# A change to a kernel

A Trainium2 kernel in raw Bass. Each change is traced through the code before it is run; then its result is given, and at the end why.

## The inputs

From the reference program:

~~~python
kernel_name = 'mk_adj_preln_d2_adj_r2_13f6dd'
~~~

The reference program's inputs, by name, type and shape:

~~~text
x: float32 [2048, 512]
adj: float32 [2048, 2048]
L0_gnn_adj_scaling_factor: float32 []
L0_gnn_weight: float32 [512, 512]
L0_gnn_wgt_alpha: float32 []
L0_gnn_act_alpha: float32 []
L0_gnn_act_alpha2: float32 []
~~~

## The kernel

This version passes the check below. Parts that the changes do not touch are left out, as marked.

~~~python
import numpy as np
import concourse.bass as bass
from concourse import mybir
from contextlib import ExitStack
P = 128
N = 2048
D = 512
T = N // P
KD = D // P
W = N // 2
# ... lines 11 to 29 stand in the diff
    ds = bass.ds
    ctx = ExitStack()
    with ctx:
        def sb(name, cols, dt=f32):
            return ctx.enter_context(nc.sbuf_tensor(name, [P, cols], dt))
        def pb(name, cols, dt=f32):
            return ctx.enter_context(nc.psum_tensor(name, [P, cols], dt))
        def sem(name):
            return ctx.enter_context(nc.semaphore(name))
        at = sb("at", T * PAIR, f16)
        feat = sb("feat", T * D)
        featp = feat[:, :].bitcast(f16)
        small = sb("small", T * D, f16)
        a_in = sb("a_in", 4 * W)
        zp = a_in[:, :].bitcast(f16)
# ... lines 45 to 51 stand in the diff
        scal = sb("scal", 4)
# ... lines 53 to 59 stand in the diff
        pause = sb("pause", 1)
        var = sb("var", 2 * T)
        inv = sb("inv", 2 * T)
        nt1 = sb("nt1", 2 * T)
        nt2 = sb("nt2", 2 * T)
        rowsum = sb("rowsum", UNITS)
        mask = sb("mask", T)
        rd = sb("rd", T)
        shift = sb("shift", T)
        cz = sb("cz", T)
        wstat = sb("wstat", 4)
        colp = sb("colp", UNITS * B)
        late_shift = sb("late_shift", T)
        cols = sb("cols", T)
        def late(tile, off, cols, dt):
            v = at[:, tile * PAIR + off:tile * PAIR + off + cols * (2 if dt == f32 else 1)]
            return v.bitcast(f32) if dt == f32 else v
        w_raw = late(14, 0, KD * D, f32)
        w_int = late(13, 0, KD * D, f16)
        hq = [late(13, 2048 + 1024 * k, 2 * D, f16) for k in range(2)]
        xq = [late(12, 2048 * k, 2 * D, f32) for k in range(2)]
        sq = [late(11, 2048 * k, 2 * D, f32) for k in range(2)]
        hT = [late(10, 1024 * k, 2 * D, f16) for k in range(2)]
        ps_a = pb("ps_a", 2 * D)
        ps_b = pb("ps_b", 2 * D)
        ps_p = pb("ps_p", 2 * D)
        ps_h = pb("ps_h", D)
        ps_m = pb("ps_m", D)
# ... lines 88 to 99 stand in the diff
            return ps_p[:, (r % 2) * D:(r % 2 + 1) * D]
        scal_in = sem("scal_in")
# ... lines 102 to 114 stand in the diff
        wst_ps = sem("wst_ps")
        w_scaled = sem("w_scaled")
        w_ready = sem("w_ready")
# ... lines 118 to 131 stand in the diff
        athi = sem("athi")
        atlo = sem("atlo")
        prod_done = sem("prod_done")
# ... lines 135 to 137 left out
        late_ready = sem("late_ready")
# ... lines 139 to 141 left out
        slo = sem("slo")
# ... lines 143 to 149 left out
        x_tiles = x.rearrange("(t p) d -> p t d", p=P)
        out_tiles = out.rearrange("(t p) d -> p t d", p=P)
# ... lines 152 to 169 stand in the diff
            return split[:, (2 * k + lo) * W:(2 * k + lo + 1) * W]
        def at_half(r, lo, h):
            return at[:, r * PAIR + lo * N + h * W:r * PAIR + lo * N + (h + 1) * W]
        def at_block(r, lo, j):
            return at[:, ds(r * PAIR + lo * N + j * P, P)]
        def at_across(h, lo, j):
            return at4[:, B * h:B * (h + 1), lo, j * P:(j + 1) * P]
        def g_part(t, lo):
            return featp[:, ds(t * 2 * D + lo * D, D)]
        def z_part(j, lo):
            if j < B:
# ... lines 181 to 195 stand in the diff
                  .then_inc(arr_sem(u), 16)
            def rows_again(u):
                sp.wait_ge(turned, before(u) + 1)
                sp.wait_ge(rs_done, before(u) + 1)
                rows(u)
            def store_x1(t):
                sp.wait_ge(x1_ready, t + 1)
# ... lines 203 to 227 stand in the diff
            for k in range(4):
                for t in range(4 * k, 4 * k + 4):
                    sp.wait_ge(x1_stored[t], 16)
                sp.dma_start(feat3[:, 4 * k:4 * k + 4, :], out_tiles[:, 4 * k:4 * k + 4, :]).then_inc(x1_back[k], 16)
            for t in range(T):
                sp.wait_ge(y_out, t + 1)
                sp.dma_start(out_tiles[:, t:t + 1, :], feat3[:, t:t + 1, :]).then_inc(out_stored, 16)
            sp.wait_ge(out_stored, 16 * T)
        @block.gpsimd
        def _(pool):
            nc.gpsimd.memset(mean_of[:, :], 1.0 / P).then_inc(consts, 1)
            nc.gpsimd.memset(ident32[:, :], 0.0).then_inc(consts, 1)
            pool.wait_ge(consts, 2)
            nc.gpsimd.affine_select(out=ident32[:, :], in_=ident32[:, :], compare_op=ALU.not_equal, fill=1.0,
# ... lines 242 to 274 stand in the diff
                  .then_inc(athi, 1)
            def normalise(n):
                if 2 * n in GROUPS:
                    act.wait_ge(shift_ready, GROUPS.index(2 * n) + 1)
                if n >= 2:
                    act.wait_ge(hq_ready, n - 1)
                for t in (2 * n, 2 * n + 1):
                    last = nc.scalar.activation(xq[n % 2][:, (t % 2) * D:(t % 2 + 1) * D], feat[:, t * D:(t + 1) * D],
                                                ACT.Relu, bias=shift[:, t:t + 1], scale=rd[:, t:t + 1])
                last.then_inc(xn_ready, 1)
# ... lines 285 to 350 stand in the diff
                act.wait_ge(x1_stored[t], 16)
                act.wait_ge(gt_ready, t + 1)
# ... lines 353 to 360 stand in the diff
                    act.wait_ge(half_used, used(v - 2))
                nc.scalar.activation(part(v % 2, 0), sum_in(v), ACT.Copy).then_inc(shi, 1)
# ... lines 363 to 389 stand in the diff
                z_hi(t)
        @block.vector
        def _(dve):
            count = [0]
            def link(ins, fill=None):
                ins.then_inc(chain, 1)
                count[0] += 1
# ... lines 397 to 412 stand in the diff
                if t % 2 == 0:
                    dve.wait_ge(x_in[t // 2], 16)
                return nc.vector.bn_stats(stats(t), feat[:, t * D:(t + 1) * D])
            def aggr(n, fill=None):
                for t in (2 * n, 2 * n + 1):
                    last = nc.vector.bn_aggr(mv[:, 2 * t:2 * t + 2], stats(t))
# ... lines 419 to 457 stand in the diff
                                               at_half(u // 2, 0, u % 2), ALU.mult, ALU.subtract).then_inc(atlo, 1)
            for k in range(KD):
                if k % 2 == 0:
                    dve.wait_ge(w_in[k // 2], 16)
                last = nc.vector.bn_stats(st[:, 6 * k:6 * k + 6], w_raw[:, k * D:(k + 1) * D])
            link(last)
            nc.vector.bn_aggr(wstat[:, 0:2], st[:, 0:6 * KD]).then_inc(wst_ready, 1)
            bn(0)
            dve.wait_ge(wst_ready, 1)
            dve.wait_ge(wst_ps, 1)
            link(nc.vector.tensor_tensor(wstat[:, 2:3], wstat[:, 0:1], ps_m[:, 0:1], ALU.subtract))
            nc.vector.scalar_tensor_tensor(wstat[:, 3:4], wstat[:, 2:3], wstat[:, 2:3], wstat[:, 1:2],
# ... lines 470 to 532 stand in the diff
                nc.vector.scalar_tensor_tensor(xr, l0_bank(r), c_out, xr, ALU.mult, ALU.add).then_inc(x1_ready, 1)
# ... lines 534 to 554 stand in the diff
                link(nc.vector.scalar_tensor_tensor(rd[:, a:b], inv[:, T + a:T + b], SG, inv[:, a:b],
# ... lines 556 to 579 stand in the diff
                                        ALU.subtract).then_inc(g_ready, 1)
            def sum_unit(v):
# ... lines 582 to 588 stand in the diff
                    link(last)
                    diag = u[:, (j % B) * P:(j % B + 1) * P]
                    last = nc.vector.scalar_tensor_tensor(diag, ident[:, :], 2 * SA, diag, ALU.mult, ALU.add)
                last.then_inc(sum_ready, 1)
            def sum_lo(v):
                dve.wait_ge(shi, v + 1)
                nc.vector.tensor_tensor(part(v % 2, 1), sum_in(v), part(v % 2, 0), ALU.subtract).then_inc(slo, 1)
            def z_lo(t):
# ... lines 597 to 630 stand in the diff
                    sum_unit(v + 1)
                sum_lo(v)
            for t in range(B, T):
                z_lo(t)
            for t in range(T):
# ... lines 636 to 638 left out
                nc.vector.scalar_tensor_tensor(xr, BANK[t % 2], 1.0 / (SA * SZ), xr, ALU.mult, ALU.add)\
                  .then_inc(y_out, 1)
        @block.tensor
        def _(pe):
            pe.wait_ge(consts, 4)
            for n, col in enumerate((0, 3)):
                pe.wait_ge(wst_ready, n + 1)
                nc.tensor.matmul(ps_m[:, n:n + 1], mean_of[:, :], wstat[:, col:col + 1], start=True, stop=True)\
# ... lines 647 to 673 stand in the diff
                last.then_inc(hT_ps, 1)
            def turn(u):
# ... lines 676 to 683 stand in the diff
                last.then_inc(turned, 1)
            def layer0(r, js):
                if js[0] == 0:
                    if 2 <= r < 14:
                        pe.wait_ge(x1_ready, r - 1)
                    pe.wait_ge(atlo, 2 * r + 2)
                for j in js:
                    if r == 0 and j % 2 == 0:
                        pe.wait_ge(sq_ready, j // 2 + 1)
                    for lo in range(2):
                        last = nc.tensor.matmul(l0_bank(r), at_block(r, lo, j), small[:, j * D:(j + 1) * D],
# ... lines 695 to 752 stand in the diff
                                pe.wait_ge(atlo, UNITS)
                            if t >= 4:
# ... lines 755 to 757 left out
                    for lo, g_lo in ((0, 0), (0, 1), (1, 0)):
                        last = nc.tensor.matmul(BANK[t], part(k, lo)[:, t * P:(t + 1) * P], g_part(j, g_lo),
                                                start=(first and lo + g_lo == 0), stop=False)
                last.then_inc(half_used, 1)
            def second_last(h, k, j, v):
                pe.wait_ge(slo, v + 1)
                if h == 0:
                    pe.wait_ge(g_ready, j + 1)
                for t in range(B):
# ... lines 767 to 769 left out
                    last.then_inc(z_ps, 1)
# ... lines 771 to 781 left out
            def third(c, n, first):
                t = 2 * c + n
                if first:
                    pe.wait_ge(z_ready, B + n + 1)
# ... lines 786 to 793 left out
                last.then_inc(y_done, 1)
# ... lines 795 to 816 left out
~~~

## The check

Each version is built for the chip and then run in the instruction-level simulator with its race detector on. The run must end, and the outputs must be finite and agree with the reference within bounds. A version can fail by a data race, a semaphore race, a deadlock, NaN or inf, wrong values, a read of memory that it has not written, or a refusal by the build. The simulator fills memory that was never written with NaN and refuses most reads of bytes that still belong to an earlier tile.

## Change 1, to the kernel above

~~~diff
--- before.py
+++ after.py
@@ -11,19 +11,18 @@
 B = W // P
 UNITS = 2 * T
 PAIR = 2 * N
-RING = 6
-EARLY = 6
-AHEAD = 14
+RING = 4
+AHEAD = 12
 ACT_LEVELS = 2 ** 4 - 1
 WGT_LEVELS = 2 ** 3 - 1
 SA = 256.0
 SG = 256.0
 SZ = 32.0
-GROUPS = (0, 2, 6, 10, T)
-LATE_GROUPS = (0, 13, 15, T)
+GROUPS = (0, 2, 4, 8, 12, T)
+LATE_GROUPS = (0, 13, T)
+LATE_SUMS = (0, 1, 2, 3)
 MAGIC = 1.5 * 2.0 ** 23
 EPS = 1e-5
-ACT_COPIES = 4
 def gnn_kernel(nc, x, adj, adj_scale, weight, wgt_alpha, act_alpha, act_alpha2, out):
     f32, f16 = mybir.dt.float32, mybir.dt.float16
     ALU, ACT, AXIS = mybir.AluOpType, mybir.ActivationFunctionType, mybir.AxisListType
@@ -45,7 +44,6 @@
         split = sb("split", 2 * 2 * W, f16)
         splitf = split[:, :].bitcast(f32)
         tmp = sb("tmp", 2 * D)
-        junk = tmp[:, 0:D].bitcast(f16)
         ident = sb("ident", P, f16)
         ident32 = sb("ident32", P)
         mean_of = sb("mean_of", P)
@@ -53,7 +51,7 @@
         rec = sb("rec", 4)
         cst = sb("cst", 8)
         c_act, c_sup, c_out, c_wgt = cst[:, 0:1], cst[:, 1:2], cst[:, 2:3], cst[:, 3:4]
-        pos_magic, b_wgt = cst[:, 4:5], cst[:, 5:6]
+        b_wgt = cst[:, 4:5]
         st = sb("st", 8 * 6)
         mv = sb("mv", T * 2)
         mv3 = mv[:, :].rearrange("p (t two) -> p t two", two=2)
@@ -88,12 +86,12 @@
         BANK = [ps_a[:, 0:D], ps_a[:, D:2 * D], ps_b[:, 0:D], ps_b[:, D:2 * D], ps_h[:, :], ps_m[:, :],
                 ps_p[:, 0:D], ps_p[:, D:2 * D]]
         def turn_bank(u):
-            return ps_a if u < EARLY or u % 2 == 0 else ps_b
+            return ps_p if u < 2 else ps_b if u % 2 == 0 else ps_a
         def turn_before(u):
-            return u if u <= EARLY else u - 1
+            return 0 if u in (0, 2) else u - 1 if u > 3 else 1 if u == 1 else 0
         hT_ps_bank = [ps_h[:, :].bitcast(f16), ps_m[:, :].bitcast(f16)]
-        def sup_bank(t):
-            return ps_b[:, (t % 2) * D:(t % 2 + 1) * D]
+        def sup_banks(m):
+            return ps_b if m % 2 == 0 else ps_a
         def l0_bank(r):
             if r >= 14:
                 return (ps_h, ps_m)[r - 14][:, :]
@@ -102,13 +100,13 @@
         w_in = [sem("w_in0"), sem("w_in1")]
         x_in = [sem(f"x_in{n}") for n in range(T // 2)]
         a_arr = [sem(f"a_arr{k}") for k in range(AHEAD)]
+        s_pre = [sem(f"s_pre{k}") for k in range(2)]
         s_arr = [sem(f"s_arr{k}") for k in range(4)]
         x1_stored = [sem(f"x1_stored{t}") for t in range(T)]
         x1_back = [sem(f"x1_back{k}") for k in range(4)]
         out_stored = sem("out_stored")
         consts = sem("consts")
         chain = sem("chain")
-        magic_set = sem("magic_set")
         var_ready = sem("var_ready")
         sd_ready = sem("sd_ready")
         wst_ready = sem("wst_ready")
@@ -118,14 +116,12 @@
         c_wgt_ready = sem("c_wgt_ready")
         shift_ready = sem("shift_ready")
         xn_ready = sem("xn_ready")
-        xq_ready = sem("xq_ready")
         hq_ready = sem("hq_ready")
         hT_ps = sem("hT_ps")
         hT_ready = sem("hT_ready")
-        hT_moved = sem("hT_moved")
         sup_ps = sem("sup_ps")
         sup_out = sem("sup_out")
-        sup_clamped = sem("sup_clamped")
+        sup_rounded = sem("sup_rounded")
         sq_ready = sem("sq_ready")
         turned = sem("turned")
         rs_done = sem("rs_done")
@@ -152,18 +148,22 @@
         feat3 = feat[:, :].rearrange("p (t d) -> p t d", d=D)
         at4 = at[:, :].rearrange("p (r two i) -> p r two i", two=2, i=N)
         def unit_in(u):
-            if EARLY <= u < AHEAD:
-                tile = (15, 9, 8, 7)[(u - EARLY) // 2]
-                return late(tile, u % 2 * 2 * W, W, f32)
-            k = u % RING if u < EARLY else (u - AHEAD) % RING
-            return a_in[:, k * W:(k + 1) * W] if k < 4 else splitf[:, (k - 4) * W:(k - 3) * W]
+            if RING <= u < AHEAD:
+                return late((9, 8, 7, 15)[(u - RING) // 2], u % 2 * 2 * W, W, f32)
+            return a_in[:, (u % RING) * W:(u % RING + 1) * W]
         def before(u):
             return u - AHEAD if u < AHEAD + RING else u - RING
-        SLOT = (2, 3, 0, 1)
-        LAST_USER = [max(u for u in range(AHEAD, UNITS) if (u - AHEAD) % RING == k) for k in SLOT]
         def sum_in(v):
-            k = SLOT[v % 4]
+            if v == 0:
+                return splitf[:, W:2 * W]
+            if v == 1:
+                return tmp[:, :]
+            k = (v - 2) % 4
             return a_in[:, k * W:(k + 1) * W]
+        def sum_arrival(v):
+            return s_pre[v] if v < 2 else s_arr[(v - 2) % 4]
+        def sum_arrivals(v):
+            return 16 if v < 2 else 16 * ((v - 2) // 4 + 1)
         def used(v):
             return v - v // T + 1
         def part(k, lo):
@@ -181,15 +181,14 @@
                 return small[:, (2 * j + lo) * D:(2 * j + lo + 1) * D]
             return zp[:, (2 * (j - B) + lo) * D:(2 * (j - B) + lo + 1) * D]
         def arr_sem(u):
-            return a_arr[u] if u < AHEAD else a_arr[(u - AHEAD) % RING]
+            return a_arr[u] if u < AHEAD else a_arr[u % RING]
+        TURNS = {r: [2 * r + 4, 2 * r + 5] for r in range(4, T - 2)}
+        TURNS.update({1: [4, 5, 6], 2: [7, 8], 3: [9, 10, 11]})
         def arrivals(u):
             return 16 if u < AHEAD else 16 * ((u - AHEAD) // RING + 2)
         @block.sync
         def _(sp):
-            for h in range(2):
-                sp.dma_start(w_raw[:, 2 * h * D:2 * (h + 1) * D].rearrange("p (k d) -> p k d", d=D),
-                             weight.rearrange("(k p) d -> p k d", p=P)[:, 2 * h:2 * h + 2, :]).then_inc(w_in[h], 16)
-            for n in range(T // 2):
+            def load_x(n):
                 sp.dma_start(feat3[:, 2 * n:2 * n + 2, :], x_tiles[:, 2 * n:2 * n + 2, :]).then_inc(x_in[n], 16)
             def rows(u):
                 sp.dma_start(unit_in(u), adj[(u // 2) * P:(u // 2 + 1) * P, (u % 2) * W:(u % 2 + 1) * W])\
@@ -203,25 +202,34 @@
                 sp.dma_start(out_tiles[:, t:t + 1, :], feat3[:, t:t + 1, :]).then_inc(x1_stored[t], 16)
             def sums(v):
                 h, j = v // T, v % T
-                sp.dma_start(sum_in(v), adj[j * P:(j + 1) * P, h * W:(h + 1) * W]).then_inc(s_arr[v % 4], 16)
-            def first_sums(v, last_user):
-                sp.wait_ge(turned, last_user + 1)
-                sp.wait_ge(rs_done, last_user + 1)
-                sums(v)
-            for u in range(AHEAD):
+                sp.dma_start(sum_in(v), adj[j * P:(j + 1) * P, h * W:(h + 1) * W]).then_inc(sum_arrival(v), 16)
+            for h in range(2):
+                sp.dma_start(w_raw[:, 2 * h * D:2 * (h + 1) * D].rearrange("p (k d) -> p k d", d=D),
+                             weight.rearrange("(k p) d -> p k d", p=P)[:, 2 * h:2 * h + 2, :]).then_inc(w_in[h], 16)
+            for n in range(4):
+                load_x(n)
+            rows(0)
+            rows(1)
+            for n in range(4, T // 2):
+                load_x(n)
+            for u in range(2, AHEAD):
                 rows(u)
+            sums(0)
+            sums(1)
             for u in range(AHEAD, UNITS):
                 rows_again(u)
-                if u % 2 and u >= 17:
-                    store_x1((u - 17) // 2)
-            for t in range(8, 12):
-                store_x1(t)
-            for v in range(4):
-                first_sums(v, LAST_USER[v])
+                if u % 2 and u >= 13:
+                    store_x1((u - 13) // 2)
+            store_x1(10)
+            for v in range(2, 6):
+                sp.wait_ge(turned, UNITS - 6 + v + 1)
+                sp.wait_ge(rs_done, UNITS - 6 + v + 1)
+                sums(v)
+            store_x1(11)
             store_x1(12)
-            for v in range(4, UNITS):
-                if v in (4, 5, 6):
-                    store_x1(v + 9)
+            for v in range(6, UNITS):
+                if v in (6, 7, 8):
+                    store_x1(v + 7)
                 sp.wait_ge(slo, v - 3)
                 sums(v)
             sp.wait_ge(z_ps, 2 * B)
@@ -242,33 +250,21 @@
                                     base=0, pattern=[[-1, P]], channel_multiplier=1).then_inc(consts, 1)
             pool.wait_ge(consts, 3)
             nc.gpsimd.tensor_copy(ident[:, :], ident32[:, :]).then_inc(consts, 1)
-            def rows_out(n):
-                pool.wait_ge(xq_ready, n + 1)
-                if n >= 2:
-                    pool.wait_ge(hT_ps, n - 1)
-                nc.gpsimd.tensor_scalar(hq[n % 2], xq[n % 2], -MAGIC, 1.0, ALU.add, ALU.mult).then_inc(hq_ready, 1)
-            def support_out(m):
-                pool.wait_ge(sup_clamped, m + 1)
-                nc.gpsimd.tensor_scalar(small[:, 2 * m * D:2 * (m + 1) * D], sq[m % 2], -MAGIC, 1.0,
-                                        ALU.add, ALU.mult).then_inc(sq_ready, 1)
-            for n in range(T // 2):
-                rows_out(n)
-                if n >= 3:
-                    support_out(n - 3)
-            for m in range(T // 2 - 3, T // 2):
-                support_out(m)
         @block.scalar
         def _(act):
-            for n, v in enumerate((adj_scale, wgt_alpha, act_alpha, act_alpha2)):
+            for n, v in ((2, act_alpha), (1, wgt_alpha), (3, act_alpha2), (0, adj_scale)):
                 act.dma_start(scal[:, n:n + 1], v.partition_broadcast(P)).then_inc(scal_in, 16)
             def root(n, a, b):
                 act.wait_ge(var_ready, n)
                 nc.scalar.activation(nt1[:, a:b], var[:, a:b], ACT.Sqrt).then_inc(sd_ready, 1)
+            def group_root(g):
+                root(g + 1, GROUPS[g] + (g > 0), GROUPS[g + 1] + 1)
+            def late_sqrt(g):
+                root(6 + g, 0 if g == 0 else T + LATE_GROUPS[g], T + LATE_GROUPS[g + 1])
             def row_sum(u):
                 act.wait_ge(arr_sem(u), arrivals(u))
-                if u:
-                    act.wait_ge(rs_done, u)
-                nc.scalar.activation(junk, unit_in(u), ACT.Copy, accum_out=rowsum[:, u:u + 1]).then_inc(rs_done, 1)
+                act.wait_ge(turned, u + 1)
+                nc.scalar.activation(unit_in(u), unit_in(u), ACT.Copy, accum_out=rowsum[:, u:u + 1]).then_inc(rs_done, 1)
             def hi_turned(u):
                 act.wait_ge(turned, u + 1)
                 nc.scalar.activation(at_half(u // 2, 0, u % 2), turn_bank(u)[:, :], ACT.Copy, scale=SA)\
@@ -285,66 +281,23 @@
             def copy_transposes(m):
                 act.wait_ge(hT_ps, m + 1)
                 if m >= 2:
-                    act.wait_ge(sup_ps, 2 * (m - 1))
-                nc.scalar.activation(hT[m % 2], hT_ps_bank[m % 2], ACT.Copy).then_inc(hT_ready, 1)
+                    act.wait_ge(sup_ps, m - 1)
+                nc.scalar.activation(hT[m % 2], hT_ps_bank[m % 2], ACT.Relu, scale=-1.0).then_inc(hT_ready, 1)
             def scale_support(m):
-                for t in (2 * m, 2 * m + 1):
-                    act.wait_ge(sup_ps, t + 1)
-                    if m >= 2:
-                        act.wait_ge(sq_ready, m - 1)
-                    nc.scalar.activation(sq[m % 2][:, (t % 2) * D:(t % 2 + 1) * D], sup_bank(t), ACT.Identity,
-                                         bias=pos_magic, scale=c_sup).then_inc(sup_out, 1)
-            def group_root(g):
-                root(g + 1, GROUPS[g] + (g > 0), GROUPS[g + 1] + 1)
-            act.wait_ge(magic_set, 1)
-            group_root(0)
-            normalise(0)
-            act.wait_ge(c_wgt_ready, 1)
-            for h in range(2):
+                act.wait_ge(sup_ps, m + 1)
+                if m >= 2:
+                    act.wait_ge(sup_rounded, m - 1)
+                nc.scalar.activation(sq[m % 2], sup_banks(m)[:, :], ACT.Relu, scale=c_sup).then_inc(sup_out, 1)
+            def scale_weights(h):
+                act.wait_ge(c_wgt_ready, 1)
                 half = w_raw[:, 2 * h * D:2 * (h + 1) * D]
                 nc.scalar.activation(half, half, ACT.Identity, bias=b_wgt, scale=c_wgt).then_inc(w_scaled, 1)
-                if h == 0:
-                    group_root(1)
-            copy_transposes(0)
-            normalise(1)
-            normalise(2)
-            group_root(2)
-            copy_transposes(1)
-            scale_support(0)
-            normalise(3)
-            hi_turned(0)
-            copy_transposes(2)
-            scale_support(1)
-            normalise(4)
-            group_root(3)
-            hi_turned(1)
-            copy_transposes(3)
-            scale_support(2)
-            normalise(5)
-            hi_turned(2)
-            scale_support(3)
-            normalise(6)
-            hi_turned(3)
-            scale_support(4)
-            normalise(7)
-            hi_turned(4)
-            scale_support(5)
-            hi_turned(5)
-            scale_support(6)
-            scale_support(7)
-            for u in range(EARLY, UNITS):
-                if u < 2 * EARLY:
-                    row_sum(2 * (u - EARLY))
-                    row_sum(2 * (u - EARLY) + 1)
-                else:
-                    row_sum(u)
-                hi_turned(u)
-            def late_root(g):
-                root(5 + g, 0 if g == 0 else T + LATE_GROUPS[g], T + LATE_GROUPS[g + 1])
             def g_tile(t):
-                act.wait_ge(late_ready, 1 + (t >= LATE_GROUPS[1]) + (t >= LATE_GROUPS[2]))
+                act.wait_ge(late_ready, 1 + (t >= LATE_GROUPS[1]))
                 if t >= 2:
                     act.wait_ge(g_ready, t - 1)
+                else:
+                    act.wait_ge(slo, 2)
                 nc.scalar.activation(tmp[:, (t % 2) * D:(t % 2 + 1) * D], feat[:, t * D:(t + 1) * D], ACT.Relu,
                                      bias=late_shift[:, t:t + 1], scale=rd[:, t:t + 1]).then_inc(gt_ready, 1)
             def g_hi(t):
@@ -353,8 +306,6 @@
                 nc.scalar.activation(g_part(t, 0), tmp[:, (t % 2) * D:(t % 2 + 1) * D], ACT.Copy).then_inc(ghi, 1)
             def sum_hi(v):
                 act.wait_ge(sum_ready, v + 1)
-                if v == 0:
-                    act.wait_ge(turned, UNITS)
                 if v >= 2 and (v - 2) % T == T - 1:
                     act.wait_ge(z_ps, B * ((v - 2) // T + 1))
                 elif v >= 2:
@@ -363,27 +314,60 @@
             def z_hi(t):
                 act.wait_ge(z_ps, t + 1)
                 nc.scalar.activation(z_part(t, 0), BANK[t % B], ACT.Copy, scale=cz[:, t:t + 1]).then_inc(zhi, 1)
-            late_root(0)
+            group_root(0)
+            normalise(0)
+            scale_weights(0)
+            group_root(1)
+            scale_weights(1)
+            normalise(1)
+            copy_transposes(0)
+            group_root(2)
+            copy_transposes(1)
+            normalise(2)
+            scale_support(0)
+            hi_turned(0)
+            normalise(3)
+            copy_transposes(2)
+            group_root(3)
+            scale_support(1)
+            hi_turned(1)
+            copy_transposes(3)
+            for n in range(4, T // 2):
+                if n == 5:
+                    group_root(4)
+                normalise(n)
+                scale_support(n - 2)
+                copy_transposes(n)
+            scale_support(T // 2 - 2)
+            scale_support(T // 2 - 1)
+            hi_turned(2)
+            hi_turned(3)
+            for u in range(4, UNITS):
+                hi_turned(u)
+                if u < 8:
+                    row_sum(2 * u - 8)
+                    row_sum(2 * u - 7)
+                else:
+                    row_sum(u)
+                if u == 22:
+                    sum_hi(0)
+                if u == 26:
+                    sum_hi(1)
+            late_sqrt(0)
             g_tile(0)
-            sum_hi(0)
             g_hi(0)
             g_tile(1)
-            sum_hi(1)
             g_hi(1)
-            late_root(1)
-            g_tile(2)
-            g_hi(2)
-            late_root(2)
+            late_sqrt(1)
             for v in range(2, T):
-                if v + 1 < T:
-                    g_tile(v + 1)
+                g_tile(v)
                 sum_hi(v)
-                if v + 1 < T:
-                    g_hi(v + 1)
+                g_hi(v)
             sum_hi(T)
+            for t in range(B - 1):
+                z_hi(t)
             sum_hi(T + 1)
-            for t in range(B):
-                z_hi(t)
+            z_hi(B - 1)
             for v in range(T + 2, UNITS):
                 sum_hi(v)
             for t in range(B, T):
@@ -397,16 +381,13 @@
                 if fill:
                     fill()
                 dve.wait_ge(chain, count[0])
-            def newton(n, a, b, fill=()):
-                fill = list(fill) + [None] * (5 - len(fill))
-                s = (lambda t: t[:, a:b])
+            def rsqrt(n, s, fill=()):
+                fill = list(fill) + [None] * (4 - len(fill))
                 dve.wait_ge(sd_ready, n)
                 link(nc.vector.reciprocal(s(inv), s(nt1)), fill[0])
                 link(nc.vector.tensor_tensor(s(nt2), s(inv), s(inv), ALU.mult), fill[1])
                 link(nc.vector.tensor_tensor(s(nt2), s(nt2), s(var), ALU.mult), fill[2])
                 link(nc.vector.tensor_scalar(s(nt2), s(nt2), -0.5, 1.5, ALU.mult, ALU.add), fill[3])
-                link(nc.vector.tensor_tensor(s(inv), s(inv), s(nt2), ALU.mult), fill[4])
-            nc.vector.memset(pos_magic, MAGIC).then_inc(magic_set, 1)
             def stats(t):
                 return st[:, 24 + 6 * (t % 4):30 + 6 * (t % 4)]
             def bn(t):
@@ -419,39 +400,46 @@
                 link(last, fill)
             def group_var(a, b):
                 nc.vector.tensor_scalar(var[:, a + 1:b + 1], mv3[:, a:b, 1], EPS, None, ALU.add).then_inc(var_ready, 1)
-            def group_scale(n, a, b, fill=()):
+            def group_scale(n, fill=()):
+                a, b = GROUPS[n], GROUPS[n + 1]
                 skip = 1 if a else 0
-                newton(n, a + skip, b + 1, fill[:5])
-                link(nc.vector.tensor_scalar(rd[:, a:b], inv[:, a + 1:b + 1], c_act, None, ALU.mult),
-                     fill[5] if len(fill) > 5 else None)
-                nc.vector.scalar_tensor_tensor(shift[:, a:b], mv3[:, a:b, 0], -1.0, rd[:, a:b],
-                                               ALU.mult, ALU.mult).then_inc(shift_ready, 1)
+                fill = list(fill) + [None] * (6 - len(fill))
+                rsqrt(n + 1, lambda t: t[:, a + skip:b + 1], fill[:4])
+                link(nc.vector.scalar_tensor_tensor(rd[:, a:b], inv[:, a + 1:b + 1], c_act, nt2[:, a + 1:b + 1],
+                                                    ALU.mult, ALU.mult), fill[4])
+                link(nc.vector.scalar_tensor_tensor(shift[:, a:b], mv3[:, a:b, 0], -1.0, rd[:, a:b],
+                                                    ALU.mult, ALU.mult), fill[5])
+                nc.vector.tensor_scalar(shift[:, a:b], shift[:, a:b], float(ACT_LEVELS), None, ALU.add)\
+                  .then_inc(shift_ready, 1)
             def quantise(n):
                 dve.wait_ge(xn_ready, n + 1)
-                nc.vector.tensor_scalar(xq[n % 2], xq[n % 2], float(ACT_LEVELS), MAGIC, ALU.min, ALU.add)\
-                  .then_inc(xq_ready, 1)
-            def copy_transposes(m):
-                dve.wait_ge(hT_ps, m + 1)
-                dve.wait_ge(sup_ps, 2 * (m - 1))
-                nc.vector.tensor_copy(hT[m % 2], hT_ps_bank[m % 2]).then_inc(hT_moved, 1)
+                if n >= 2:
+                    dve.wait_ge(hT_ps, n - 1)
+                nc.vector.tensor_scalar(hq[n % 2], xq[n % 2], -(MAGIC + ACT_LEVELS), MAGIC, ALU.add, ALU.add)\
+                  .then_inc(hq_ready, 1)
+            def round_support(m):
+                dve.wait_ge(sup_out, m + 1)
+                nc.vector.tensor_scalar(small[:, 2 * m * D:2 * (m + 1) * D], sq[m % 2], MAGIC, -MAGIC,
+                                        ALU.add, ALU.add).then_inc(sup_rounded, 1)
             def clip_support(m):
-                dve.wait_ge(sup_out, 2 * m + 2)
-                nc.vector.tensor_scalar(sq[m % 2], sq[m % 2], MAGIC, MAGIC + ACT_LEVELS, ALU.max, ALU.min)\
-                  .then_inc(sup_clamped, 1)
+                dve.wait_ge(sup_rounded, m + 1)
+                both = small[:, 2 * m * D:2 * (m + 1) * D]
+                nc.vector.tensor_scalar(both, both, float(ACT_LEVELS), None, ALU.min).then_inc(sq_ready, 1)
             def round_weights(h):
-                half = w_raw[:, 2 * h * D:2 * (h + 1) * D]
                 dve.wait_ge(w_scaled, h + 1)
-                return nc.vector.tensor_scalar(half, half, MAGIC, MAGIC + WGT_LEVELS, ALU.add, ALU.min)
+                return nc.vector.tensor_scalar(w_int[:, 2 * h * D:2 * (h + 1) * D], w_raw[:, 2 * h * D:2 * (h + 1) * D],
+                                               MAGIC, -MAGIC, ALU.add, ALU.add)
             def weights_out(h):
-                nc.vector.tensor_scalar(w_int[:, 2 * h * D:2 * (h + 1) * D], w_raw[:, 2 * h * D:2 * (h + 1) * D],
-                                        MAGIC - WGT_LEVELS, -MAGIC, ALU.max, ALU.add).then_inc(w_ready, 1)
+                half = w_int[:, 2 * h * D:2 * (h + 1) * D]
+                nc.vector.tensor_scalar(half, half, float(WGT_LEVELS), float(-WGT_LEVELS), ALU.min, ALU.max)\
+                  .then_inc(w_ready, 1)
             def column_sum(u):
                 dve.wait_ge(athi, u + 1)
                 nc.vector.tensor_reduce(colp[:, u * B:(u + 1) * B],
                                         turn_bank(u)[:, :].rearrange("p (b i) -> p b i", i=P), AXIS.X, ALU.add)
             def column_sum_late(u):
                 both = at4[:, u // 2, :, (u % 2) * W:(u % 2 + 1) * W].rearrange("p two (b i) -> p b two i", i=P)
-                nc.vector.tensor_reduce(colp[:, u * B:(u + 1) * B], both, AXIS.XY, ALU.add)
+                return nc.vector.tensor_reduce(colp[:, u * B:(u + 1) * B], both, AXIS.XY, ALU.add)
             def lo_turned(u):
                 dve.wait_ge(athi, u + 1)
                 nc.vector.scalar_tensor_tensor(at_half(u // 2, 1, u % 2), turn_bank(u)[:, :], SA,
@@ -470,63 +458,71 @@
                                            ALU.mult, ALU.add).then_inc(wst_ready, 1)
             link(bn(1))
             aggr(0)
+            dve.wait_ge(scal_in, 64)
+            nc.vector.reciprocal(rec[:, :], scal[:, :])
             dve.wait_ge(wst_ps, 2)
             nc.vector.tensor_scalar(var[:, 0:1], ps_m[:, 1:2], float(D * D) / float(D * D - 1), None, ALU.mult)
             group_var(GROUPS[0], GROUPS[1])
-            dve.wait_ge(scal_in, 64)
-            link(nc.vector.reciprocal(rec[:, :], scal[:, :]), lambda: bn(2))
             def scales():
-                nc.vector.tensor_scalar(c_act, rec[:, 2:3], float(ACT_LEVELS), None, ALU.mult)
+                nc.vector.tensor_scalar(c_act, rec[:, 2:3], -float(ACT_LEVELS), None, ALU.mult)
                 nc.vector.tensor_scalar(c_sup, scal[:, 2:3], scal[:, 1:2], 1.0 / WGT_LEVELS, ALU.mult, ALU.mult)
+            def more_scales():
                 nc.vector.tensor_scalar(c_out, rec[:, 0:1], scal[:, 0:1], scal[:, 3:4], ALU.mult, ALU.mult)
-            def more_scales():
+            def weights_scale():
+                link(nc.vector.tensor_tensor(inv[:, 0:1], inv[:, 0:1], nt2[:, 0:1], ALU.mult))
+                link(nc.vector.tensor_scalar(c_wgt, inv[:, 0:1], rec[:, 1:2], float(WGT_LEVELS), ALU.mult, ALU.mult))
+                nc.vector.tensor_scalar(b_wgt, ps_m[:, 0:1], c_wgt, -1.0, ALU.mult, ALU.mult).then_inc(c_wgt_ready, 1)
+            def last_scales():
                 nc.vector.tensor_scalar(c_sup, c_sup, rec[:, 3:4], None, ALU.mult)
                 nc.vector.tensor_scalar(c_out, c_out, 1.0 / (ACT_LEVELS * SA), None, ALU.mult)
-            def weights_scale():
-                nc.vector.tensor_scalar(c_wgt, inv[:, 0:1], rec[:, 1:2], float(WGT_LEVELS), ALU.mult, ALU.mult)
-            group_scale(1, GROUPS[0], GROUPS[1], [scales, None, more_scales, None, None, weights_scale])
+            group_scale(0, [scales, more_scales])
+            weights_scale()
+            last_scales()
+            bn(2)
             link(bn(3))
-            nc.vector.tensor_scalar(b_wgt, ps_m[:, 0:1], c_wgt, -1.0, ALU.mult, ALU.mult).then_inc(c_wgt_ready, 1)
-            aggr(1, lambda: bn(4))
-            link(bn(5))
+            aggr(1)
+            group_var(GROUPS[1], GROUPS[2])
+            bn(4)
+            quantise(0)
+            group_scale(1)
+            link(round_weights(0), lambda: bn(5))
+            weights_out(0)
+            link(round_weights(1), lambda: bn(6))
+            weights_out(1)
             aggr(2)
-            group_var(GROUPS[1], GROUPS[2])
-            quantise(0)
-            group_scale(2, GROUPS[1], GROUPS[2], [lambda: round_weights(0), lambda: round_weights(1)])
-            weights_out(0)
-            weights_out(1)
-            bn(6)
             link(bn(7))
+            aggr(3)
+            group_var(GROUPS[2], GROUPS[3])
             quantise(1)
-            aggr(3, lambda: bn(8))
-            link(bn(9))
-            aggr(4)
-            group_var(GROUPS[2], GROUPS[3])
+            group_scale(2, [lambda: bn(8), None, lambda: bn(9)])
+            aggr(4, lambda: bn(10))
+            link(bn(11))
+            aggr(5)
+            group_var(GROUPS[3], GROUPS[4])
             quantise(2)
-            group_scale(3, GROUPS[2], GROUPS[3], [lambda: bn(10), None, lambda: bn(11)])
-            clip_support(0)
-            aggr(5, lambda: bn(12))
-            link(bn(13))
+            round_support(0)
+            lo_turned(0)
+            group_scale(3, [lambda: clip_support(0), None, lambda: bn(12)])
             quantise(3)
-            aggr(6, lambda: bn(14))
+            link(bn(13), lambda: round_support(1))
+            aggr(6, lambda: clip_support(1))
+            lo_turned(1)
+            bn(14)
             link(bn(15))
             aggr(7)
-            group_var(GROUPS[3], GROUPS[4])
-            lo_turned(0)
-            clip_support(1)
+            group_var(GROUPS[4], GROUPS[5])
             quantise(4)
-            group_scale(4, GROUPS[3], GROUPS[4])
-            lo_turned(1)
-            for n in range(ACT_COPIES + 1, T // 2):
-                clip_support(n - 3)
+            round_support(2)
+            group_scale(4, [lambda: clip_support(2)])
+            for n in range(5, T // 2):
                 quantise(n)
-                copy_transposes(n - 1)
-                lo_turned(n - 3)
-            copy_transposes(T // 2 - 1)
-            clip_support(5)
-            lo_turned(5)
-            clip_support(6)
-            clip_support(7)
+                round_support(n - 2)
+                clip_support(n - 2)
+            for m in range(T // 2 - 2, T // 2):
+                round_support(m)
+                clip_support(m)
+            lo_turned(2)
+            lo_turned(3)
             def x1_tile(r):
                 dve.wait_ge(prod_done, r + 1)
                 xr = feat[:, r * D:(r + 1) * D]
@@ -534,21 +530,18 @@
                 dve.wait_ge(x1_ready, r + 1)
                 link(nc.vector.bn_stats(stats(r), xr))
                 nc.vector.bn_aggr(mv[:, 2 * r:2 * r + 2], stats(r))
-            for r in range(12):
-                column_sum(2 * r + EARLY)
-                lo_turned(2 * r + EARLY)
-                x1_tile(r)
-                if r < EARLY:
-                    column_sum_late(r)
-                column_sum(2 * r + EARLY + 1)
-                lo_turned(2 * r + EARLY + 1)
+            def turned_out(u):
+                column_sum(u)
+                lo_turned(u)
             def late_var(g):
                 a, b = LATE_GROUPS[g], LATE_GROUPS[g + 1]
                 link(nc.vector.memset(pause[:, :], 0.0))
                 nc.vector.tensor_scalar(var[:, T + a:T + b], mv3[:, a:b, 1], EPS, None, ALU.add).then_inc(var_ready, 1)
             def late_scale(g):
                 a, b = LATE_GROUPS[g], LATE_GROUPS[g + 1]
-                newton(5 + g, 0 if g == 0 else T + a, T + b)
+                first = 0 if g == 0 else T + a
+                rsqrt(6 + g, lambda t: t[:, first:T + b])
+                link(nc.vector.tensor_tensor(inv[:, first:T + b], inv[:, first:T + b], nt2[:, first:T + b], ALU.mult))
                 if g == 0:
                     link(nc.vector.tensor_tensor(inv[:, 0:T], inv[:, 0:T], mask[:, :], ALU.mult))
                     nc.vector.tensor_scalar(cz[:, :], inv[:, 0:T], 0.5 * SZ / (SA * SG), None, ALU.mult)
@@ -556,24 +549,6 @@
                                                     ALU.mult, ALU.mult))
                 nc.vector.scalar_tensor_tensor(late_shift[:, a:b], mv3[:, a:b, 0], -1.0, rd[:, a:b],
                                                ALU.mult, ALU.mult).then_inc(late_ready, 1)
-            link(nc.vector.memset(pause[:, :], 0.0))
-            link(nc.vector.tensor_scalar(colp[:, 0:EARLY * B], colp[:, 0:EARLY * B], 1.0 / SA, None, ALU.mult))
-            column_sum(30)
-            lo_turned(30)
-            x1_tile(12)
-            column_sum(31)
-            lo_turned(31)
-            rs3 = rowsum[:, :].rearrange("p (t two) -> p t two", two=2)
-            link(nc.vector.memset(pause[:, :], 0.0))
-            nc.vector.tensor_reduce(cols[:, :], colp[:, :].rearrange("p (r t) -> p t r", t=T), AXIS.X, ALU.add)
-            dve.wait_ge(rs_done, UNITS)
-            link(nc.vector.tensor_tensor(nt2[:, 0:T], rs3[:, :, 0], rs3[:, :, 1], ALU.add))
-            link(nc.vector.tensor_tensor(nt2[:, 0:T], nt2[:, 0:T], cols[:, :], ALU.add))
-            link(nc.vector.tensor_scalar(nt2[:, 0:T], nt2[:, 0:T], 0.5, 1.0, ALU.mult, ALU.add))
-            link(nc.vector.tensor_scalar(mask[:, :], nt2[:, 0:T], 0.0, None, ALU.is_gt))
-            nc.vector.tensor_scalar(var[:, 0:T], nt2[:, 0:T], 1e-30, None, ALU.max)
-            late_var(0)
-            late_scale(0)
             def g_low(t):
                 dve.wait_ge(ghi, t + 1)
                 nc.vector.tensor_tensor(g_part(t, 1), tmp[:, (t % 2) * D:(t % 2 + 1) * D], g_part(t, 0),
@@ -582,7 +557,7 @@
                 h, j = v // T, v % T
                 u = sum_in(v)
                 u3 = u.rearrange("p (t i) -> p t i", i=P)
-                dve.wait_ge(s_arr[v % 4], 16 * (v // 4 + 1))
+                dve.wait_ge(sum_arrival(v), sum_arrivals(v))
                 link(nc.vector.scalar_tensor_tensor(u3, u3, SA, at_across(h, 0, j), ALU.mult, ALU.add))
                 last = nc.vector.tensor_tensor(u3, u3, at_across(h, 1, j), ALU.add)
                 if j // B == h:
@@ -597,34 +572,58 @@
                 dve.wait_ge(zhi, t + 1)
                 nc.vector.scalar_tensor_tensor(z_part(t, 1), BANK[t % B], cz[:, t:t + 1], z_part(t, 0),
                                                ALU.mult, ALU.subtract).then_inc(z_ready, 1)
-            sum_unit(0)
+            for r in range(1, 14):
+                now = TURNS[r]
+                turned_out(now[0])
+                x1_tile(r - 1)
+                for u in now[1:]:
+                    turned_out(u)
+                if r - 4 in LATE_SUMS:
+                    column_sum_late(r - 4)
+                if r == 8:
+                    sum_unit(0)
+                if r == 9:
+                    sum_lo(0)
+                if r == 10:
+                    sum_unit(1)
+                if r == 11:
+                    sum_lo(1)
+            a, b = LATE_SUMS[0] * B, (LATE_SUMS[-1] + 1) * B
+            link(nc.vector.memset(pause[:, :], 0.0))
+            link(nc.vector.tensor_scalar(colp[:, a:b], colp[:, a:b], 1.0 / SA, None, ALU.mult))
+            nc.vector.tensor_reduce(cols[:, :], colp[:, :].rearrange("p (r t) -> p t r", t=T), AXIS.X, ALU.add)
+            rs3 = rowsum[:, :].rearrange("p (t two) -> p t two", two=2)
+            dve.wait_ge(rs_done, UNITS)
+            link(nc.vector.tensor_tensor(nt2[:, 0:T], rs3[:, :, 0], rs3[:, :, 1], ALU.add))
+            link(nc.vector.tensor_tensor(nt2[:, 0:T], nt2[:, 0:T], cols[:, :], ALU.add))
+            link(nc.vector.tensor_scalar(nt2[:, 0:T], nt2[:, 0:T], 0.5, 1.0, ALU.mult, ALU.add))
+            link(nc.vector.tensor_scalar(mask[:, :], nt2[:, 0:T], 0.0, None, ALU.is_gt))
+            nc.vector.tensor_scalar(var[:, 0:T], nt2[:, 0:T], 1e-30, None, ALU.max)
+            late_var(0)
+            late_scale(0)
             x1_tile(13)
-            sum_lo(0)
             g_low(0)
-            sum_unit(1)
+            sum_unit(2)
+            g_low(1)
             x1_tile(14)
+            sum_unit(3)
+            x1_tile(15)
             late_var(1)
-            sum_lo(1)
-            g_low(1)
             late_scale(1)
-            sum_unit(2)
-            x1_tile(15)
-            late_var(2)
+            sum_lo(2)
             g_low(2)
-            late_scale(2)
-            sum_lo(2)
-            g_low(3)
             for v in range(3, T):
-                sum_unit(v)
+                if v + 1 < T:
+                    sum_unit(v + 1)
                 sum_lo(v)
-                if v + 1 < T:
-                    g_low(v + 1)
+                g_low(v)
             sum_unit(T)
             sum_unit(T + 1)
             sum_lo(T)
+            for t in range(B - 1):
+                z_lo(t)
             sum_lo(T + 1)
-            for t in range(B):
-                z_lo(t)
+            z_lo(B - 1)
             sum_unit(T + 2)
             for v in range(T + 2, UNITS):
                 if v + 1 < UNITS:
@@ -647,27 +646,23 @@
                   .then_inc(wst_ps, 1)
             def keep_warm(products):
                 for _ in range(products):
-                    nc.tensor.matmul(ps_p[:, D:D + P], mean_of[:, :], mean_of[:, :], start=True, stop=True)
-            def wait_copied(m):
-                if m < ACT_COPIES:
-                    pe.wait_ge(hT_ready, m + 1)
-                else:
-                    pe.wait_ge(hT_moved, m - ACT_COPIES + 1)
+                    nc.tensor.matmul(ps_a[:, D:D + P], mean_of[:, :], mean_of[:, :], start=True, stop=True)
             def support(m):
-                wait_copied(m)
-                for t in (2 * m, 2 * m + 1):
-                    if t >= 2:
-                        pe.wait_ge(sup_out, t - 1)
+                pe.wait_ge(hT_ready, m + 1)
+                if m >= 2:
+                    pe.wait_ge(sup_out, m - 1)
+                for t in range(2):
                     for k in range(KD):
-                        last = nc.tensor.matmul(sup_bank(t), hT[m % 2][:, ((t % 2) * KD + k) * P:((t % 2) * KD + k + 1) * P],
+                        last = nc.tensor.matmul(sup_banks(m)[:, t * D:(t + 1) * D],
+                                                hT[m % 2][:, (t * KD + k) * P:(t * KD + k + 1) * P],
                                                 w_int[:, k * D:(k + 1) * D], start=(k == 0), stop=(k == KD - 1))
-                    last.then_inc(sup_ps, 1)
+                last.then_inc(sup_ps, 1)
             def transpose_rows(n):
                 pe.wait_ge(hq_ready, n + 1)
                 if n == 1:
                     pe.wait_ge(c_wgt_ready, 1)
                 if n >= 2:
-                    wait_copied(n - 2)
+                    pe.wait_ge(hT_ready, n - 1)
                 for k in range(2 * KD):
                     last = nc.tensor.transpose(hT_ps_bank[n % 2][:, k * P:(k + 1) * P], hq[n % 2][:, k * P:(k + 1) * P],
                                                ident[:, :])
@@ -676,8 +671,8 @@
                 pe.wait_ge(arr_sem(u), arrivals(u))
                 if turn_before(u):
                     pe.wait_ge(atlo, turn_before(u))
-                if u == EARLY + 1:
-                    pe.wait_ge(sup_out, T)
+                if u in (2, 3):
+                    pe.wait_ge(sup_out, T // 2 - 3 + u)
                 for k in range(B):
                     last = nc.tensor.transpose(turn_bank(u)[:, k * P:(k + 1) * P], unit_in(u)[:, k * P:(k + 1) * P],
                                                ident32[:, :])
@@ -695,58 +690,52 @@
                                                 start=(j == 0 and lo == 0), stop=(j == T - 1 and lo == 1))
                 if js[-1] == T - 1:
                     last.then_inc(prod_done, 1)
-            keep_warm(26)
+            keep_warm(14)
             transpose_rows(0)
-            keep_warm(8)
+            keep_warm(4)
+            transpose_rows(1)
             pe.wait_ge(w_ready, 2)
             support(0)
-            transpose_rows(1)
-            keep_warm(3)
-            support(1)
             turn(0)
             transpose_rows(2)
-            keep_warm(3)
-            support(2)
+            support(1)
             turn(1)
             transpose_rows(3)
-            keep_warm(2)
+            support(2)
+            transpose_rows(4)
             support(3)
+            transpose_rows(5)
+            layer0(0, [0, 1])
+            support(4)
+            transpose_rows(6)
+            layer0(0, [2, 3])
+            support(5)
+            transpose_rows(7)
+            layer0(0, [4, 5])
+            support(6)
+            layer0(0, [6, 7])
+            support(7)
+            layer0(0, [8, 9])
             turn(2)
-            transpose_rows(4)
-            support(4)
+            layer0(0, [10, 11])
             turn(3)
-            layer0(0, [0, 1])
-            transpose_rows(5)
-            support(5)
-            turn(4)
-            layer0(0, [2, 3])
-            transpose_rows(6)
-            support(6)
-            turn(5)
-            layer0(0, [4, 5])
-            transpose_rows(7)
-            support(7)
-            layer0(0, [6, 7])
-            layer0(0, [8, 9])
-            layer0(0, [10, 11])
-            layer0(0, [12, 13])
-            layer0(0, [14, 15])
-            turn(EARLY)
-            layer0(1, list(range(B)))
-            turn(EARLY + 1)
-            layer0(1, list(range(B, T)))
-            for r in range(2, 14):
-                turn(2 * r + EARLY - 2)
-                layer0(r, list(range(B)))
-                turn(2 * r + EARLY - 1)
-                layer0(r, list(range(B, T)))
+            layer0(0, [12, 13, 14, 15])
+            for r in range(1, 14):
+                now = TURNS[r]
+                turn(now[0])
+                layer0(r, list(range(0, 4)))
+                turn(now[1])
+                layer0(r, list(range(4, 10)))
+                if len(now) > 2:
+                    turn(now[2])
+                layer0(r, list(range(10, T)))
             layer0(14, list(range(T)))
             layer0(15, list(range(T)))
             def second(h, first, k, j, v):
                 pe.wait_ge(slo, v + 1)
                 if h == 0:
                     pe.wait_ge(g_ready, j + 1)
-                for t in range(B):
+                for t in (0, 1, 2, 3, 6, 7, 4, 5) if first and h == 0 else range(B):
                     if first:
                         if h == 0:
                             if t == 0:
~~~

### Trace

1. Hunks, in order.
- Constants: `RING` 6→4, `AHEAD` 14→12, `GROUPS` has five groups, `LATE_GROUPS` two, `LATE_SUMS` is new.
- Buffers: `junk` goes and `b_wgt` moves to `cst[:, 4:5]`. Units 0/1 turn in `ps_p`, even ones in `ps_b`, odd ones in `ps_a`. `sup_banks(m)` alternates `ps_b`/`ps_a`.
- Semaphores: `s_pre` and `sup_rounded` arrive; `magic_set`, `xq_ready`, `hT_moved` and `sup_clamped` go.
- `unit_in`, `sum_in` (v=0 in `splitf`, v=1 in `tmp`), `arr_sem` and `TURNS` are new or changed; the SP order changes.
- Pool loses its rounding work. ACT sums rows in place and changes order. DVE takes over the rounding, with `c_act` negative. PE order changes, and so does the first bank order of `second`.

2. Unit slots. Units 0–3 sit in `a_in`, 4–11 in late tiles 9, 8, 7, 15, and 12 on in `a_in` slot u%4. `before(12)=0` and `before(16)=12`: same slot each time. `arrivals(12)=32` on `a_arr[0]`, `arrivals(16)=48`. Counts agree, and each reload waits `turned` and `rs_done` of the prior user.

3. In-place row sum: `activation(unit_in(u), unit_in(u), ...)` now writes. Can it hit PE's read? `act.wait_ge(turned, u + 1)` orders it. The `rs_done` order is 0,1 at u=4, then 2,3, 4,5, 6,7, then 8 on: monotone, so counts name units. The old `rs_done` wait protected the shared `junk`; each output is now separate.

4. Late tiles are overwritten as `at`. Unit 8 in tile 7 is overwritten by `hi_turned(14)` on the same engine. That waits `turned` 15; `turn(14)` waits `atlo` 13, so `lo_turned(12)` is done, which waited `athi` 13 from an ACT instruction queued after `row_sum(8)`. The Trainium skill gives ACT as strict FIFO. `lo_turned(14)` over unit 9 waits `athi` 15, later still. Tiles 8, 9 and 15 are written by units 16, 18 and 30, with more slack.

5. PSUM. `turn(1)` waits `atlo` 1 and `layer0(0)` waits `atlo` 2, so `ps_p` is drained before products. `turn(2)` into `ps_b` waits `sup_out` 7 (m=6, the last even one); `turn(3)` into `ps_a` waits 8 (m=7). `turn(4)` waits `atlo` 3, the drain of unit 2; `turn(5)` waits 4. `column_sum` precedes `lo_turned` on DVE, so it is covered. `support(m)` waits `sup_out` m-1, the drain of m-2. `transpose_rows(1)` into `ps_m` waits `c_wgt_ready`, after the `b_wgt` read. No collision found.

6. Quantising arithmetic. `rd` is negative and `shift` gains 15, so `xq = Relu(15 - a·x)`. Adding `-(MAGIC + 15)` rounds to integer, since that magnitude lies between 2^23 and 2^24; adding MAGIC gives minus the clipped rounded value. `ACT.Relu, scale=-1.0` restores the sign and clips below zero. Support is Relu, round, then `min` 15; weights are rounded, then clipped ±7. The f16 integers are exact in the kept range.

7. Newton factors. `rsqrt` leaves `inv` unrefined and `nt2` as factor; `rd = inv*c_act*nt2` includes it. `weights_scale` refines `inv[:, 0:1]`, and `late_scale` refines its whole range. The unlinked `rec` reciprocal is read in `scales` only after `sd_ready` 1, which depends through ACT on `group_var`, queued after it. `last_scales` follows several `link`s; ACT's first use of `c_sup` comes through `w_ready`, later on DVE.

8. DVE chains. The `shift` in-place add follows a `link`; `weights_out` follows a linked `round_weights`; `clip_support` waits `sup_rounded`. Statistic slots go by t%4: `bn(8)` comes after `aggr(2)`, `bn(10)` after `aggr(3)`, `bn(12)` after `aggr(4)`, `bn(14)` after `aggr(5)`. Each is free. `bn(9)` and `bn(12)`, as fills, are followed by links before their `aggr`.

9. Prologue deadlock? ACT `copy_transposes(2)` needs `hT_ps` 3, hence `quantise(2)`, which needs `normalise(2)`: queued before. DVE `group_scale(3)` needs `group_root(3)`, behind `hi_turned(0)`, `normalise(3)` and that copy: all supplied. PE `turn(1)` needs `lo_turned(0)`, queued before `group_scale(3)`. `group_scale(4)` needs `group_root(4)`, behind `copy_transposes(4)`, which needs `quantise(4)` (queued before) and `sup_ps` 3. For n=5, `round_support(3)` needs `support(3)`, which needs `copy_transposes(3)`. PE's `layer0(0,[2,3])` needs `sq_ready` 2; the tail needs 8. All advance. `shift_ready` indices 1–5 match n=0,1,2,4,6.

10. Main loop. `TURNS` covers 4–31 once: r=1 has 4,5,6; r=3 has 9,10,11; r=8 has 20,21; r=13 has 30,31. At r=1 `turn(6)` needs `atlo` 5, `lo_turned(4)`. At r=2 `layer0` needs `x1_ready` 1 and `atlo` 6; at r=13, `atlo` 28. DVE's `x1_tile(r-1)` follows PE's prior product. Column sums skip units 0–3; `column_sum_late(r-4)` at r=4..7 fills these four, and `colp[:, 0:32]` alone is rescaled.

11. Early sums. `sums(0)` enters `splitf[:, W:2W]`, which is `part(1)`. `sum_hi(1)` overwrites it; is `sum_lo(0)` finished? `sum_ready` 2 comes from `sum_unit(1)` (r=10), after `sum_lo(0)` (r=9) on DVE with links between. `sums(1)` fills `tmp` (1024 columns = W), and `g_tile(0)`/`g_tile(1)` wait `slo` 2, so the last `tmp` read is done. `sum_unit(0)` at r=8 reads tiles 0–7, units 0–15, all turned by r=5. ACT's `sum_hi(0)` after unit 22 needs only r=8 work; `sum_hi(1)` after 26 needs r=10. No cycle.

12. SP. `store_x1` 0–9 run at u=13..31, each behind DVE's progress: u=13 needs `x1_tile(0)` at r=1, whose units were loaded up front. `sums(2..5)` wait users 28..31 of slots 0..3. `sums(6)` waits `slo` 3, the drain of v=2. `s_arr` counts 16, 32 agree. Stores 13–15 come before `sums` 6–8; DVE does all three tiles before `sum_lo(2)`.

13. Tail. `var_ready`/`sd_ready` reach 6 and 7 for two late groups; `x1_tile(12)` precedes `late_var(0)` and `x1_tile(15)` precedes `late_var(1)`. `late_ready` 2 is asked from t=13. `sum_hi(2)` needs `half_used` 1, hence drained banks; all x1 tiles precede `sum_lo(2)` on DVE. At the switch, `sum_hi(17)` needs `z_ps` 8, while `z_lo(7)` follows `sum_lo(17)`: neither side needs the later half's products. The waits at `if t >= 4` are left out; the new order visits 6,7 (`ps_p`) before 4,5, consistent with drains 12–15.

14. Forecast. No fault stands. The riskiest access is the in-place row sum together with `tmp`/`split` reuse, closed by `act.wait_ge(turned, u + 1)`, `act.wait_ge(slo, 2)` and the `sum_ready` order. The remaining doubt is the unseen bank waits and rounding ties. The version is expected to pass.

Verdict before the run: it passes the check (chance of passing: 82 in 100).

### Result

The version passed the check. It also gave the right result on a Trainium2 chip.

## Why change 1 passed

A near version failed with a data race:

~~~text
RaceCondition: Single-core race (core 0)
READ(st) without proper synchronization with prior op WRITE(st) which is DVE instruction #47, but this READ is only synchronized with DVE instructions through #46.
Prior Instruction I-856 : DVE BNStats out=[dt.float32@st_set+30:[[48, 128], [1, 6]]] in=[dt.float32@feat_set+2560:[[8192, 128], [1, 512]]] 
Current Instruction I-862 : DVE BNStatsAggregate out=[dt.float32@mv_set+10:[[32, 128], [1, 2]]] in=[dt.float32@st_set+30:[[48, 128], [1, 6]]]  update:S[chain]++1
~~~

From that version to this one (the hunks that bear on the fault; 2 others are left out):

~~~diff
--- before.py
+++ after.py
@@ -483,41 +483,41 @@
             aggr(1)
             group_var(GROUPS[1], GROUPS[2])
+            bn(4)
             quantise(0)
             group_scale(1)
-            link(round_weights(0), lambda: bn(4))
+            link(round_weights(0), lambda: bn(5))
             weights_out(0)
-            link(round_weights(1), lambda: bn(5))
+            link(round_weights(1), lambda: bn(6))
             weights_out(1)
-            quantise(1)
-            aggr(2, lambda: bn(6))
+            aggr(2)
             link(bn(7))
             aggr(3)
             group_var(GROUPS[2], GROUPS[3])
+            quantise(1)
             group_scale(2, [lambda: bn(8), None, lambda: bn(9)])
-            quantise(2)
-            round_support(0)
-            aggr(4, lambda: clip_support(0))
-            bn(10)
-            quantise(3)
+            aggr(4, lambda: bn(10))
             link(bn(11))
             aggr(5)
             group_var(GROUPS[3], GROUPS[4])
+            quantise(2)
+            round_support(0)
             lo_turned(0)
-            round_support(1)
-            group_scale(3, [lambda: bn(12), lambda: clip_support(1), lambda: bn(13)])
+            group_scale(3, [lambda: clip_support(0), None, lambda: bn(12)])
+            quantise(3)
+            link(bn(13), lambda: round_support(1))
+            aggr(6, lambda: clip_support(1))
             lo_turned(1)
+            bn(14)
+            link(bn(15))
+            aggr(7)
+            group_var(GROUPS[4], GROUPS[5])
             quantise(4)
-            aggr(6, lambda: bn(14))
-            link(bn(15))
-            aggr(7, lambda: round_support(2))
-            group_var(GROUPS[4], GROUPS[5])
-            clip_support(2)
-            group_scale(4)
-            quantise(5)
-            for n in range(6, T // 2):
-                round_support(n - 3)
+            round_support(2)
+            group_scale(4, [lambda: clip_support(2)])
+            for n in range(5, T // 2):
                 quantise(n)
-                clip_support(n - 3)
-            for m in range(T // 2 - 3, T // 2):
+                round_support(n - 2)
+                clip_support(n - 2)
+            for m in range(T // 2 - 2, T // 2):
                 round_support(m)
                 clip_support(m)
~~~

The narrow place is the statistics pipeline on the Vector queue. `link(ins, fill)` puts the completion increment and wait on `ins`; a `fill` issued after `ins` is not covered by that wait.

In the near version `bn(5)` was the fill of `link(round_weights(1), ...)`. After it came only `weights_out(1)` and `quantise(1)`, whose `xn_ready` wait says nothing about `bn(5)`, and then `aggr(2)`. The message fits: the write at `st_set+30` from `feat_set+2560` is `stats(5)` from tile 5, and the reader writing `mv_set+10` is tile 5's aggregate. The synchronisation reached #46, likely `round_weights(1)`, while `bn(5)` is #47.

This version shifts the fills one place: `bn(4)` goes before `quantise(0)`, `bn(5)` follows `round_weights(0)`, and the linked `round_weights(1)` then comes behind `bn(5)`, so its wait covers it. `bn(6)`, the new last fill, is not read until `aggr(3)`, with the links of `aggr(2)` and `bn(7)` between. The remaining fills also have a linked instruction before their aggregate.

The rule is from the message and the Trainium skill: on the Vector engine a same-engine read after a write needs a wait or an explicit drain, and the DRAIN after every op is no visibility fence.

The trace in hindsight. Step 8 came nearest the deciding place: it recounted the four slots of `st` and saw links after the fills `bn(9)` and `bn(12)`. It did not test `bn(5)` and `bn(6)`, the fills around `round_weights`, of which the near version's message singles out `bn(5)`. Step 14 ranked the in-place row sum and the `tmp`/`split` reuse first; those are closed as stated, but the read of `st` was the tighter risk. Step 13 leaned on left-out bank waits after `if t >= 4`. The pass settles that doubt and the rounding-tie doubt for the check's inputs, and the separate chip run gave the right result.

To carry over. When Vector work is reordered around a helper that links one instruction and issues a fill after it, check for each fill that its own increment or that of a later Vector compute instruction is waited for, or that an explicit drain stands, before the fill's output is read on that engine.
